# A change to a kernel

A Trainium2 kernel in raw Bass. Each change is traced through the code before it is run; then its result is given, and at the end why.

## The inputs

From the reference program:

~~~python
kernel_name = 'mk_decoder_postln_d2_seqx_r8_2d2056'
~~~

The reference program's inputs, by name, type and shape:

~~~text
x: float32 [2, 512, 128]
ctx_768: float32 [2, 77, 96]
mask_BxS_bf1: bool [2, 512]
mask_BxS2_bf1: bool [2, 77]
L0_attn_w_attn: float32 [128, 384]
L0_attn_w_proj: float32 [128, 128]
L0_xattn_Wq: float32 [128, 128]
L0_xattn_Wk: float32 [96, 128]
L0_xattn_Wv: float32 [96, 128]
L0_xattn_W_film_in: float32 [128, 256]
L0_xattn_b_film_in: float32 [256]
L0_xattn_W_film_out: float32 [128, 256]
L0_xattn_b_film_out: float32 [256]
L0_xattn_g_norm_in: float32 [128]
L0_xattn_b_norm_in: float32 [128]
L0_xattn_g_norm_out: float32 [128]
L0_xattn_b_norm_out: float32 [128]
L0_xattn_g_ffn: float32 [128]
L0_xattn_b_ffn: float32 [128]
L0_xattn_W1: float32 [128, 512]
L0_xattn_b1: float32 [512]
L0_xattn_W2: float32 [512, 128]
L0_xattn_b2: float32 [128]
L0_xattn_log_dt: float32 [128]
L0_xattn_A_re: float32 [128, 64]
L0_xattn_A_im: float32 [128, 64]
L0_xattn_C_re: float32 [128, 64]
L0_xattn_C_im: float32 [128, 64]
L0_xattn_D_skip: float32 [128]
L0_xattn_mod_gate: float32 []
L0_ffn_sim_matrix: float32 [128, 16]
L0_ffn_gates: float32 [16]
L0_ffn_q_proj: float32 [16, 128, 64]
L0_ffn_k_proj: float32 [16, 128, 64]
L0_ffn_v_proj: float32 [16, 128, 64]
L0_ffn_o_proj: float32 [16, 64, 128]
L1_attn_Wq: float32 [64, 128]
L1_attn_Wk: float32 [64, 128]
L1_attn_Wv: float32 [64, 128]
L1_attn_Qc: float32 [8, 64, 64]
L1_attn_Vc: float32 [8, 64, 128]
L1_attn_Wa_w: float32 [512, 128]
L1_attn_Wa_b: float32 [512]
L1_attn_Wo: float32 [128, 1024]
L1_attn_gamma: float32 [128]
L1_attn_beta: float32 [128]
L1_xattn_Wq: float32 [128, 128]
L1_xattn_bq: float32 [128]
L1_xattn_Wk: float32 [96, 128]
L1_xattn_bk: float32 [128]
L1_xattn_Wv: float32 [96, 128]
L1_xattn_bv: float32 [128]
L1_xattn_Wo: float32 [128, 128]
L1_xattn_bo: float32 [128]
L1_ffn_Wg: float32 [128, 16]
L1_ffn_W1: float32 [16, 128, 256]
L1_ffn_b1: float32 [16, 256]
L1_ffn_W11: float32 [16, 128, 256]
L1_ffn_b11: float32 [16, 256]
L1_ffn_W2: float32 [16, 256, 128]
L1_ffn_b2: float32 [16, 128]
L1_ffn_Ws1: float32 [128, 512]
L1_ffn_bs1: float32 [512]
L1_ffn_Ws11: float32 [128, 512]
L1_ffn_bs11: float32 [512]
L1_ffn_Ws2: float32 [512, 128]
L1_ffn_bs2: float32 [128]
~~~

## The kernel

This version passes the check below. Parts that the changes do not touch are left out, as marked.

~~~python
from contextlib import ExitStack
import numpy as np
import concourse.bass as bass
from concourse import mybir
F32 = mybir.dt.float32
BF16 = mybir.dt.bfloat16
U8 = mybir.dt.uint8
U32 = mybir.dt.uint32
ALU = mybir.AluOpType
ACT = mybir.ActivationFunctionType
AX = mybir.AxisListType
P = 128
B, T, C = 2, 512, 128
NT = B * T // P
HT = NT // B
BANKS = 8
F32R = mybir.dt.float32r
VERY_LOW = -3.0e38
def spread(ap, axis, shape):
    return ap.unsqueeze(axis).broadcast_to(shape)
# ... lines 21 to 24 left out
        ins = pe.matmul(out, weights[w], data[d], start=(start and n == 0),
                        stop=(stop and n == 2), **kw)
# ... lines 27 to 33 left out
        self.eng, self.sem, self.n = eng, sem, start
    def mark(self, ins):
        ins.then_inc(self.sem, 1)
        self.n += 1
    def wait(self):
        self.eng.wait_ge(self.sem, self.n)
# ... lines 40 to 44 left out
        self.ps, self.filled, self.drained, self.use = ps, filled, drained, use
# ... lines 46 to 48 left out
    def ready(self, eng):
        eng.wait_ge(self.filled, self.use)
    def taken(self, eng):
        eng.wait_ge(self.drained, self.use)
class Ring:
    def __init__(self, core):
        self.core, self.uses = core, [0] * BANKS
# ... lines 56 to 68 left out
        self.filled = [self.sem(f"bank{k}_filled") for k in range(BANKS)]
        self.drained = [self.sem(f"bank{k}_drained") for k in range(BANKS)]
        self.ring = Ring(self)
# ... lines 72 to 78 left out
    def sem(self, name):
        return self.ctx.enter_context(self.nc.semaphore(name))
# ... lines 81 to 95 left out
        for group, dst, src in self.to_load:
# ... lines 97 to 104 left out
        self.core, self.at, self.end = core, at, end
# ... lines 106 to 112 left out
        self.core.tiles[name] = self(name, shape, dt)
# ... lines 114 to 116 left out
        self.core = core
# ... lines 118 to 127 left out
        self.core = core
# ... lines 129 to 137 left out
    def dve(self, dve, step, src, dst, eps=1e-5, ready=None):
        k = self.on_dve % 2
        self.on_dve += 1
        var, root, square = self.var[:, k], self.root[:, k], self.square[:, k]
        for i in range(HT):
            step.mark(dve.bn_stats(self.stats[:, k, i], src[:, i]))
        step.wait()
        for i in range(HT):
            step.mark(dve.bn_aggr(self.mean_var[:, k, i], self.stats[:, k, i]))
        step.wait()
        dve.tensor_scalar(var, self.mean_var[:, k, :, 1], eps, None, ALU.add).then_inc(self.variance_ready, 1)
        dve.wait_ge(self.root_ready, self.on_dve)
        step(dve.tensor_tensor(square, root, root, ALU.mult))
        step(dve.scalar_tensor_tensor(square, square, -0.5, var, ALU.mult, ALU.mult))
        step(dve.scalar_tensor_tensor(root, square, 1.5, root, ALU.add, ALU.mult))
        for i in range(HT):
            ins = dve.tensor_scalar(dst[:, i], src[:, i], self.mean_var[:, k, i, 0:1], root[:, i:i + 1],
                                    ALU.subtract, ALU.mult)
            if ready is None:
                step.mark(ins)
            else:
                ins.then_inc(ready, 1)
# ... lines 160 to 162 left out
    def act(self, act, step):
        k = self.on_act % 2
        self.on_act += 1
        act.wait_ge(self.variance_ready, self.on_act)
        step(act.activation(self.log[:, k], self.var[:, k], ACT.Ln))
        act.activation(self.root[:, k], self.log[:, k], ACT.Exp, scale=-0.5).then_inc(self.root_ready, 1)
# ... lines 169 to 173 left out
def load_all(core, x):
# ... lines 175 to 192 left out
    core.ident16, core.bias16 = (core.tile(n, [P, P], BF16) for n in ("ident16", "bias16"))
    core.size = core.tile("x_size", [P, NT + NE])
    core.gates = core.nc.dram_tensor("ea_gates", [NE, B, T], F32, kind="Internal").ap()
    core.rounded, core.w_split = core.sem("ea_operands_rounded"), core.sem("ea_weights_split")
    named = [p for p in plan if p[0] != "x"]
    for group, name, shape, dt, _ in named:
        if name in KEPT:
            core.resident(name, shape or list(io[name].shape), dt)
    core.experts_at = core.room("experts_room", EXPERTS_ROOM, core.experts)
    core.first_at = core.room("first_room", FIRST_ROOM, core.early)
    core.first = Region(core, core.first_at, core.first_at + FIRST_ROOM)
    for group, name, shape, dt, _ in named:
# ... lines 205 to 210 left out
    core.to_load_first = [p for p in plan if p[0] == "ssk"]
    core.to_load = [p for p in plan if p[0] != "ssk"]
def load_waves(core, waves, experts):
    io = core.io
    core.waves_to_load = send(core, [("kernel_dft", whole(waves.resident(n, [P, LT, T])), io[n].rearrange("(l p) f -> p l f", p=P))
                for n in ("cos_lag", "sin_lag")])
    experts.resident("w_qkv", list(io["w_qkv"].shape))
    experts.resident("w_o", [P, NE // 2, P])
    core.experts_to_load = send(core, [("ea", whole(core.tiles["w_qkv"]), io["w_qkv"]),
                ("ea", whole(core.tiles["w_o"]), io["w_o"].rearrange("(j e) d c -> (e d) j c", e=2))])
def whole(tile):
    return tile[tuple(slice(None) for _ in tile.shape)]
def late(core, plan, group, name, shape=None, dt=F32, src=None):
# ... lines 224 to 240 left out
    plan.append(("em", whole(core.tiles["em_causal"]), io["causal"]))
    core.slots = core.nc.dram_tensor("em_slots", [SLOTS * P, ROW], F32, kind="Internal").ap()
    core.results = core.nc.dram_tensor("em_results", [(2 * NT + SLOTS) * P, P], F32, kind="Internal").ap()
    core.pool_dma = [core.sem(f"em_pool_dma{n}_landed") for n in range(NT)]
# ... lines 245 to 250 left out
            plan.append(("em", core.tiles[name][:, units], io[name][:, units]))
# ... lines 252 to 254 left out
    for group, _, _ in plan:
        counts[group] = counts.get(group, 0) + 16
    for group, n in counts.items():
        core.loaded[group] = (core.sem(f"{group}_loaded"), n)
    return plan
def linear_attention(core, sb, kernel, x, out):
    H, D = 16, C // 16
    STRIPS, SH = 4, 4
    SW = P // STRIPS
    DIAG = SW + D
    def sem(name):
        return core.sem("lin_" + name)
# ... lines 267 to 270 left out
    qT = sb("lin_qT", [P, NT, P])
# ... lines 272 to 275 left out
    ones = sb("lin_ones", [P, P])
# ... lines 277 to 279 left out
    exp_of = sb("lin_exp_of", [P, 2, 512])
    relu_of = sb("lin_relu_of", [P, 2, 512])
    q_strip = sb("lin_q_strip", [P, 2, SH, P])
    scores = sb("lin_scores", [P, 2, STRIPS, SH, P])
# ... lines 284 to 286 left out
    features = []
# ... lines 288 to 300 left out
    for stage, g in order():
        plan += [f"{n[:2]}{g}{n[2:]}" if stage == "features" else f"{n}{g}" for n in stage_banks[stage]]
    ring = core.ring.plan(plan, range(STRIPS, BANKS - 1))
    running = core.bank[BANKS - 1][:, 0:2 * P]
    scored = core.banks[:, 0:STRIPS, :].rearrange("p r (j t) -> p r j t", j=SH)
# ... lines 306 to 312 stand in the diff
    scores_ready, scores_masked = sem("scores_ready"), sem("scores_masked")
# ... lines 314 to 318 left out
    def half(b):
        return slice(HT * b, HT * b + HT)
# ... lines 321 to 324 left out
    def tensor(pe):
        core.wait_loaded(pe, "x", "lin")
        def project_features(b):
# ... lines 328 to 337 left out
            for half in range(2):
                s = ring[f"ks{b}{half}"]
                s.claim(pe)
                for i in range(2):
                    ins = pe.matmul(s.ps[:, 2 * i * P:2 * (i + 1) * P], xT[:, 2 * half + i], w_attn[:, P:3 * P],
# ... lines 343 to 349 stand in the diff
            for r in range(STRIPS):
                pe.matmul(core.bank[r][:, :], kT[strip(r), g], q_strip[strip(r), g % 2], start=True,
                          stop=True).then_inc(scores_ready, 1)
        def gather(g):
# ... lines 354 to 356 left out
            if g == 0:
# ... lines 358 to 364 stand in the diff
                pe.matmul(running[:, 0:P], k_rows[:, g], v_diagonal(g), start=first, stop=False,
                          skip_group_check=True)
                pe.matmul(running[:, P:2 * P], k_rows[:, g], ones[:, :], start=False, stop=True,
# ... lines 368 to 390 left out
    def scalar(act):
        def features_of(b):
            s = ring[f"xT{b}"]
            s.ready(act)
            act.copy(xT[:, :], s.ps[:, :]).then_inc(s.drained, 1)
            if b == 0:
                load_exp_and_log(act)
            for n in range(4 * b, 4 * b + 4):
                name, _, _ = features[n]
# ... lines 400 to 406 stand in the diff
                w = 512 if name[1] != "s" else 2 * P
                act.activation(exp_of[:, n % 2, 0:w], src, ACT.Exp).then_inc(elu_exp, 1)
                ins = act.activation(relu_of[:, n % 2, 0:w], src, ACT.Relu)
                if name[1] != "s":
                    ins.then_inc(s.drained, 1)
                else:
                    ins.then_inc(k_rows_relu, 1)
                    act.wait_ge(pads_ready, 2)
                    g = HT * b + 2 * (int(name[3]))
                    for i in range(2):
                        ins = act.copy(v_diagonal(g + i),
                                       s.ps[:, (2 * i + 1) * P:(2 * i + 2) * P].rearrange(
# ... lines 419 to 425 stand in the diff
            pool.wait_ge(pads_ready, 2)
            pool.memset(diagonal(one_pad[:, :]), 1.0).then_inc(pads_ready, 1)
# ... lines 428 to 440 stand in the diff
            dve.tensor_reduce(strip_head[:, :], head_of[:, :].rearrange("p (r j) -> p j r", r=STRIPS), AX.X,
                              ALU.add).then_inc(heads_ready, 1)
            for side in range(2):
                step.mark(dve.tensor_copy(same_head[:, side].rearrange("p (h d) -> p h d", h=H),
                                          spread(head_of[:, :], 2, [P, H, D])))
            step.wait()
        def features_of(b):
            for n in range(4 * b, 4 * b + 4):
                name, dst, _ = features[n]
                dve.wait_ge(elu_exp, n + 1)
                if name[1] != "s":
                    ring[name].taken(dve)
                    w = 512
                else:
                    dve.wait_ge(k_rows_relu, 2 * b + n % 4 - 1)
# ... lines 456 to 462 stand in the diff
                ring[f"y{g - 2}"].ready(dve)
            dve.tensor_tensor(scores[:, g % 2].rearrange("p r j t -> p (r j) t"),
                              scored.rearrange("p r j t -> p (r j) t"),
                              spread(causal[:, :], 1, [P, H, P]), ALU.mult).then_inc(scores_masked, 1)
# ... lines 467 to 488 left out
        def norm(b):
# ... lines 490 to 493 left out
NMODE, HD2, G = 64, 32, 77
LA, LB = 32, 16
# ... lines 496 to 499 left out
class StateSpaceKernel:
    def __init__(self, core, region):
        def sb(name, shape, dt=F32):
            return region("ssk_" + name, shape, dt)
        def sem(name):
            return core.sem("ssk_" + name)
        self.core, self.t = core, core.tiles
        self.wave = [sb(f"near_wave{n}", [P, P, LB]) for n in range(2)]
        self.angle = sb("far_angle", [P, P, LA])
# ... lines 509 to 511 left out
        self.small = [sb(f"small{n}", [P, P]) for n in range(10)]
        self.round = sb("round", [P, 1])
        self.far = self.t["far"]
# ... lines 515 to 522 left out
        self.fractions, self.sines = sem("fractions"), sem("sines")
        self.sizes = sem("sizes")
        self.weights_ready = sem("weights_ready")
        self.near_done, self.far_done = core.sem("near_done"), core.sem("far_done")
        self.taps_out, self.taps_in = core.sem("taps_out"), core.sem("taps_in")
    def half(self, n):
        return slice(n * P // 2, (n + 1) * P // 2)
    def turn_of(self, which, n):
        return 2 * (which == "far") + n + 1
# ... lines 532 to 535 left out
        for group, dst, src in self.core.to_load_first:
# ... lines 537 to 544 left out
    def small_waves(self, act):
        small, turn = self.small, float(2 * np.pi)
# ... lines 547 to 552 left out
    def near_turns(self, act, n):
        act.wait_ge(self.turn_ready, 1)
        for b in range(LB):
            act.activation(self.wave[n][:, :, b], self.turn[:, :], ACT.Identity, scale=float(b),
                           bias=self.t["ssk_phase"][:, 1 + n:2 + n]).then_inc(self.angles, 1)
    def far_turns(self, act):
        for a in range(LA):
            act.activation(self.angle[:, :, a], self.turn[:, :], ACT.Identity, scale=float(LB * a),
                           bias=self.t["ssk_phase"][:, 0:1]).then_inc(self.angles, 1)
    def wholes(self, act, which, n):
        act.wait_ge(self.round_ready, 1)
        act.wait_ge(self.angles, LB * (n + 1) if which == "near" else 2 * LB + LA)
        if which == "far":
            act.wait_ge(self.fractions, self.turn_of("near", n))
        act.activation(self.whole[n], self.flat(which, n), ACT.Identity, bias=self.round[:, 0:1]
                       ).then_inc(self.whole_ready, 1)
    def fraction(self, dve, which, n):
        dve.wait_ge(self.whole_ready, self.turn_of(which, n))
# ... lines 571 to 573 left out
    def sine(self, act, which, n):
        x = self.flat(which, n)
        act.wait_ge(self.fractions, self.turn_of(which, n))
        act.activation(x, x, ACT.Sin, scale=-float(2 * np.pi)).then_inc(self.sines, 1)
    def near_sizes_of(self, act):
        act.wait_ge(self.z_ready, 1)
        for b in range(LB):
            act.activation(self.near[:, :, b], self.zr[:, :], ACT.Exp, scale=float(b)).then_inc(self.sizes, 1)
    def far_sizes_of(self, act, lags):
        act.wait_ge(self.fractions, self.turn_of("far", 1))
        for a in lags:
            act.activation(self.far[:, :, a], self.zr[:, :], ACT.Exp, scale=float(LB * a)
                           ).then_inc(self.sizes, 1)
    def turns(self, dve, step):
        are, aim = self.t["modes"][:, 0], self.t["modes"][:, 1]
        turn, small = self.turn[:, :], self.small
        self.core.wait_loaded(dve, "ssk")
        dve.wait_ge(self.dt_ready, 1)
        dve.tensor_tensor(self.zr[:, :], self.dt[:, :], are, ALU.mult).then_inc(self.z_ready, 1)
# ... lines 593 to 596 left out
        dve.tensor_tensor(small[1][:, :], turn, small[4][:, :], ALU.subtract).then_inc(self.small_fraction, 1)
    def steps_to_weights(self, dve, step):
# ... lines 599 to 601 left out
        th, sin, half, em, cm, re, im, nr, ni, q = (self.small[n][:, :] for n in (0, 2, 3, 4, 5, 6, 7, 8, 9, 1))
# ... lines 603 to 609 left out
        step(dve.tensor_tensor(nr, cre, re, ALU.mult))
        step(dve.tensor_tensor(q, cim, im, ALU.mult))
        step(dve.tensor_tensor(nr, nr, q, ALU.subtract))
# ... lines 613 to 625 stand in the diff
        dve.scalar_tensor_tensor(cm, cm, 2.0, re, ALU.mult, ALU.mult).then_inc(self.weights_ready, 1)
        step(dve.tensor_tensor(em, ni, are, ALU.mult))
# ... lines 628 to 634 stand in the diff
        pool.wait_ge(self.weights_ready, 2)
        pool.wait_ge(self.sines, self.turn_of("near", 1))
# ... lines 637 to 640 left out
        step.wait()
        for d in parts:
            w = [x[:, d] for x in self.wave]
            step.mark(pool.tensor_tensor(w[0], w[0], w[1], ALU.add))
        step.wait()
# ... lines 646 to 660 stand in the diff
                                self.near[:, 32 * j + d], start=True, stop=True, skip_group_check=True)
# ... lines 662 to 671 left out
def cross_attention_ssm(core, x, x_ready, out):
    nc = core.nc
    t = core.tiles
    H = 4
    sb, late = core.first, core.tail
    def sem(name):
        return core.sem("xa_" + name)
    ident = t["ident"]
    rows = {n: t["rows"][:, a:b] for n, (a, b) in core.rows.items()}
    bias = {n: t["cols"][:, a:b] for n, (a, b) in core.cols.items()}
    xT = sb("xa_xT", [P, HT, P])
# ... lines 683 to 689 stand in the diff
    left = sb("xa_left", [P, 2, H, G])
    top = sb("xa_top", [P, 2, 4, H, 8])
    prob = sb("xa_prob", [P, 2, H, G])
    total = sb("xa_total", [P, 2, H])
# ... lines 694 to 699 stand in the diff
        late.resident(name, [P, LT, P])
    meanT = late("xa_meanT", [G, NT, P])
    cT = late("xa_cT", [P, NT, P])
    film = late("xa_film", [P, NT, 4, P])
# ... lines 704 to 714 left out
    ring = core.ring.plan(plan, range(6))
# ... lines 716 to 725 left out
    ring.update(core.ring.plan([n for stage, b in order[2:] for n in work[b][stage]], (3, 4, 5, 6, 0, 1, 2, 7)))
    consts_ready, ones_ready = sem("consts_ready"), sem("ones_ready")
    selected, shifted = sem("selected"), sem("shifted")
    exps = sem("exps")
    mean_ready = sem("mean_ready")
# ... lines 731 to 737 stand in the diff
    part_ready, y_ready = sem("part_ready"), sem("y_ready")
# ... lines 739 to 741 left out
    def half(b):
        return slice(HT * b, HT * b + HT)
# ... lines 744 to 749 left out
    def tensor(pe):
        def consts():
# ... lines 752 to 765 left out
            pe.matmul(s.ps[:, :], ones[:, :], t["film_bias"][:, :], start=True, stop=True).then_inc(s.filled, 1)
        def queries(b):
# ... lines 768 to 777 left out
        def score(g):
# ... lines 779 to 788 stand in the diff
            s.claim(pe)
            for n, name in enumerate(("g_ffn", "b_ffn")):
                ins = pe.matmul(s.ps[:, n:n + 1], rows[name][0:1, :], ones[:, 0:1], start=True, stop=True,
# ... lines 792 to 800 left out
        def kernel_of():
            core.wait_loaded(pe, "kernel_dft")
            pe.wait_ge(core.kernel.taps_in, 16)
# ... lines 804 to 811 left out
        def mean_of(b):
# ... lines 813 to 816 left out
                ins = pe.transpose(s.ps[0:G, i * P:(i + 1) * P], mean[:, HT * b + i], ident[:, :])
# ... lines 818 to 823 stand in the diff
            pe.matmul(s.ps[:, :], v[:, b], meanT[:, half(b)], start=True, stop=True).then_inc(s.filled, 1)
            s.taken(pe)
# ... lines 826 to 833 stand in the diff
            for name, w in ((f"xr{b}", t["cos_half"]), (f"xi{b}", t["sin_half"])):
# ... lines 835 to 881 left out
    def scalar(act, step):
        def move(name, dst, src=None):
            s = ring[name]
            s.ready(act)
            act.copy(dst, s.ps[:, :] if src is None else src(s)).then_inc(s.drained, 1)
        def values():
            move("values", v[:, :, :], lambda s: s.ps[0:G, 0:B * P])
# ... lines 889 to 900 stand in the diff
            if b == 0:
                ring["b1"].taken(act)
            for j in range(4):
                s = ring[f"up{b}{j}"]
                s.ready(act)
                act.activation(up[:, j, half(b)], s.ps[:, :].rearrange("p (i t) -> p i t", i=HT), ACT.Gelu,
                               bias=b1[:, j:j + 1]).then_inc(s.drained, 1)
        def taps():
            move("taps", lags[:, :, :], lambda s: s.ps[:, :].rearrange("p (d b) -> p b d", b=LB))
        def columns_of():
            move("norm_cols", norm_cols[:, :], lambda s: s.ps[:, 0:2])
            ring["norm_cols"].taken(act)
            act.mul(w1[:, :], t["xa_w1"][:, :], norm_cols[:, 0:1]).then_inc(w1_ready, 1)
# ... lines 914 to 919 left out
        def round_experts():
            core.wait_loaded(act, "ea_small", "ea")
            act.copy(core.ident16[:, :], ident[:, :]).then_inc(core.rounded, 1)
# ... lines 923 to 931 stand in the diff
            if g >= 2:
                pool.wait_ge(mean_ready, g - 1)
            pool.tensor_tensor(prob[:, k], score[:, k], spread(top[:, k, 0, :, 0], 2, [P, H, G]),
                               ALU.subtract).then_inc(shifted, 1)
        def weigh(g):
# ... lines 937 to 940 left out
        def average(g):
# ... lines 942 to 946 left out
        def scale(b):
            hb = half(b)
            filmed(pool, b)
            pool.wait_ge(normed, b + 1)
            step(pool.tensor_tensor(u[:, hb], u[:, hb], film[:, hb, 0], ALU.mult))
            pool.tensor_tensor(u[:, hb], u[:, hb], film[:, hb, 1], ALU.add).then_inc(u_ready, 1)
        def skip(b):
# ... lines 954 to 958 left out
            pool.tensor_tensor(film[:, hb, 3], film[:, hb, 3], x[:, hb], ALU.add).then_inc(carried_ready, 1)
# ... lines 960 to 965 left out
        def move_bias(b):
            pool.wait_ge(x_ready, HT * (b + 1))
            pool.tensor_tensor(x_bias[:, half(b)], x[:, half(b)], spread(rows["b_out"], 1, [P, HT, P]),
                               ALU.add).then_inc(x_bias_ready, 1)
        def split_experts(n):
# ... lines 971 to 996 stand in the diff
                    if r:
                        dve.wait_ge(step.sem, step.n - (H - 1))
                    step.mark(dve.max(top[:, k, r, hh], src[:, k, hh]))
                for hh in range(H):
                    dve.wait_ge(step.sem, step.n - (H - 1))
# ... lines 1002 to 1016 left out
        def film_of(b):
            for g in range(HT * b, HT * b + HT):
                s = ring[f"film{g}"]
                s.ready(dve)
                dve.scalar_tensor_tensor(film[:, g].rearrange("p k c -> p (k c)"), s.ps[:, :],
                                         rows["mod_gate"],
                                         film_const[:, :, :, :].rearrange("p o k c -> p (o k c)"),
                                         ALU.mult, ALU.add).then_inc(s.drained, 1)
        def scale(b):
            hb = half(b)
            filmed(dve, b)
            dve.wait_ge(normed, b + 1)
            step(dve.tensor_tensor(u[:, hb], u[:, hb], film[:, hb, 0], ALU.mult))
            dve.tensor_tensor(u[:, hb], u[:, hb], film[:, hb, 1], ALU.add).then_inc(u_ready, 1)
# ... lines 1031 to 1044 left out
        def combine(b):
            dve.wait_ge(part_ready, 2 * b + 2)
            dve.tensor_tensor(yr[:, :], part[0][:, :], part[1][:, :], ALU.subtract).then_inc(y_ready, 1)
# ... lines 1048 to 1051 left out
        def modulate(b):
# ... lines 1053 to 1061 left out
            dve.tensor_tensor(xt[:, hb], xt[:, hb], film[:, hb, 3], ALU.add).then_inc(xt_ready, 1)
# ... lines 1063 to 1065 left out
        def finish(b):
# ... lines 1067 to 1074 left out
            step.wait()
# ... lines 1076 to 1084 left out
        def setup():
# ... lines 1086 to 1088 left out
            for b in range(B):
# ... lines 1090 to 1098 stand in the diff
            s = ring["consts"]
            s.ready(dve)
            const = s.ps[:, :].rearrange("p (o k c) -> p o k c", o=2, k=2)
            step.mark(dve.tensor_scalar(film_const[:, :, 0], const[:, :, 0], rows["mod_gate"], 1.0, ALU.mult,
                                        ALU.add))
            dve.tensor_scalar(film_const[:, :, 1], const[:, :, 1], rows["mod_gate"], None, ALU.mult
                              ).then_inc(s.drained, 1)
            s.taken(dve)
            step.wait()
        def move_b1():
            s = ring["b1"]
            s.ready(dve)
            dve.tensor_tensor(b1[:, :], s.ps[:, 0:4], bias["xa_b1"], ALU.add).then_inc(s.drained, 1)
        def begin():
            dve.memset(ones[:, :], 1.0).then_inc(ones_ready, 1)
# ... lines 1114 to 1117 left out
def first_layers(core, x, mid, out):
    nc = core.nc
    lin_at = core.first.end - LIN_ROOM
    core.tail = Region(core, lin_at, core.first.end)
    experts = Region(core, core.experts_at, core.experts_at + EXPERTS_ROOM)
    kernel = core.kernel = StateSpaceKernel(core, experts)
# ... lines 1124 to 1126 left out
    core.w_high, core.w_low = (high_and_low(f"w_qkv_{n}", [P, NE // 2, 3 * HD], F32R) for n in ("high", "low"))
    lin = linear_attention(core, Region(core, lin_at, core.first.end), kernel, x, mid)
    ssm = cross_attention_ssm(core, mid, lin["ready"], out)
    assert core.first.at <= lin_at
    with nc.Block() as block:
        @block.sync
        def _(sp):
            core.issue_loads(sp)
            sp.wait_ge(kernel.near_done, 4)
# ... lines 1136 to 1142 stand in the diff
        def _(pe):
            one, two = lin["tensor"](pe), ssm["tensor"](pe)
            for stage, g in lin["order"]():
# ... lines 1146 to 1148 left out
            for g in range(HT):
                two["score"](g)
            two["queries"](1)
            two["taps"]()
            two["columns"]()
            two["score"](4)
            two["mean"](0)
            two["film"](0)
            two["score"](5)
            two["kernel"]()
            two["score"](6)
            two["forth"](0)
            two["score"](7)
            two["back"](0)
            two["mean"](1)
            two["film"](1)
            two["up"](0)
# ... lines 1166 to 1172 left out
        def _(act):
            step = core.steps(act, "act")
            one, two = lin["scalar"](act), ssm["scalar"](act, step)
# ... lines 1176 to 1181 left out
            for n in range(2):
                kernel.near_turns(act, n)
                kernel.wholes(act, "near", n)
            kernel.far_turns(act)
# ... lines 1186 to 1192 stand in the diff
                    kernel.sine(act, which, n)
            load_exp_and_log(act)
            kernel.far_sizes_of(act, range(0, LA // 2))
# ... lines 1196 to 1215 stand in the diff
            core.norm.act(act, step)
            two["context"](1)
            two["turned"](0)
# ... lines 1219 to 1225 left out
            for _ in range(2 * B - 1):
                core.norm.act(act, step)
            core.keep("act", step)
# ... lines 1229 to 1246 stand in the diff
                if g + 1 == HT:
                    two["shift"](HT)
            two["skip"](1)
# ... lines 1250 to 1257 left out
        def _(dve):
            step = core.steps(dve, "dve")
            one, two = lin["vector"](dve, step), ssm["vector"](dve, step)
            kernel.turns(dve, step)
            one["heads"]()
# ... lines 1263 to 1275 stand in the diff
                elif g in (4, 5):
# ... lines 1277 to 1290 stand in the diff
            two["select"](2)
# ... lines 1292 to 1294 left out
            two["b1"]()
# ... lines 1296 to 1302 stand in the diff
            two["invert"](5)
# ... lines 1304 to 1318 left out
            step.wait()
            core.keep("dve", step)
NE, HD = 16, 64
def expert_attention(core, x, out):
    nc = core.nc
    t = core.tiles
    with ExitStack() as ctx:
        def sb(name, shape, dt=F32):
            return core.tile("ea_" + name, shape, dt, ctx)
        def sem(name):
            return ctx.enter_context(nc.semaphore("ea_" + name))
        ident = t["ident"]
        rows = {n: t["rows"][:, a:b] for n, (a, b) in core.rows.items()}
# ... lines 1332 to 1338 left out
        ones = sb("ones", [P, P])
# ... lines 1340 to 1343 left out
        scale = sb("scale", [P, NT, NE])
# ... lines 1345 to 1358 left out
        qT, kT = sb("qT", [HD, NT, P]), sb("kT", [HD, NT, P])
# ... lines 1360 to 1368 left out
        ring = core.ring.plan(["xT0", "size", "xT1", "logit"], range(4, BANKS))
# ... lines 1370 to 1387 left out
        def half(b):
            return slice(HT * b, HT * b + HT)
        keep_busy = KeepBusy(core, 4)
        with nc.Block() as block:
            @block.sync
            def _(sp):
# ... lines 1394 to 1398 left out
                for b in range(B):
                    for n in range(2):
                        one = core.gates[n:NE:2, b, :]
# ... lines 1402 to 1404 left out
            def _(pe):
# ... lines 1406 to 1446 left out
                def score(g):
# ... lines 1448 to 1779 left out
NP = NH // 2
# ... lines 1781 to 1783 left out
BEFORE, WHOLE, AFTER, OWN, NSC = 0, NB, NB + 1, 2 * NB + 1, 3 * NB + 1
# ... lines 1785 to 1788 left out
        def sb(name, shape, dt=F32):
            return core.tile("ga_" + name, shape, dt, ctx)
        def sem(name):
            return ctx.enter_context(nc.semaphore("ga_" + name))
        ident = t["ident"]
        rows = {n: t["rows"][:, a:b] for n, (a, b) in core.rows.items()}
# ... lines 1795 to 1802 left out
        ones = sb("ones", [P, P])
# ... lines 1804 to 1813 left out
        scale_log, scale = two("scale_log", NP, NSC), sb("scale", [P, 3, NP, NSC])
        k_rows = two("k_rows", NP, P)
        scores = two("scores", 2, NP, P)
# ... lines 1817 to 1837 left out
        ring = core.ring.plan(plan, range(BANKS))
# ... lines 1839 to 1854 left out
        def half(b):
            return slice(HT * b, HT * b + HT)
# ... lines 1857 to 2280 left out
def cross_attention(core, x, out):
    nc = core.nc
    t = core.tiles
    H, D = 16, C // 16
    CLAMP = 10000.0
    AHEAD = 4
    STRIPS, SH = 4, 4
    SW = P // STRIPS
    with ExitStack() as ctx:
        def sb(name, shape, dt=F32):
            return core.tile("ca_" + name, shape, dt, ctx)
        def sem(name):
            return ctx.enter_context(nc.semaphore("ca_" + name))
        ident = t["ident"]
        rows = {n: t["rows"][:, a:b] for n, (a, b) in core.rows.items()}
        bias = {n: t["cols"][:, a:b] for n, (a, b) in core.cols.items()}
        xT = sb("xT", [P, NT, P])
        qT = sb("qT", [P, NT, P])
# ... lines 2299 to 2324 left out
        ring = core.ring.plan(plan, range(STRIPS, BANKS))
        core.slots_cleared = core.sem("slots_cleared")
# ... lines 2327 to 2331 left out
        shifted, exps = sem("shifted"), sem("exps")
        x_bias_ready = sem("x_bias_ready")
        def half(b):
            return slice(HT * b, HT * b + HT)
# ... lines 2336 to 2551 left out
HE = 256
# ... lines 2553 to 2560 left out
def expert_mlp(core, x, out):
    nc = core.nc
    t = core.tiles
    with ExitStack() as ctx:
        def sb(name, shape, dt=F32):
            return core.tile("em_" + name, shape, dt, ctx)
        def sem(name):
            return ctx.enter_context(nc.semaphore("em_" + name))
        ident = t["ident"]
        rows = {n: t["rows"][:, a:b] for n, (a, b) in core.rows.items()}
# ... lines 2571 to 2575 left out
        ones = sb("ones", [P, P])
# ... lines 2577 to 2603 left out
        NS, NW, NY = 4, 3, NT
# ... lines 2605 to 2607 left out
        weights = sb("weights", [P, NW, 2, HE])
# ... lines 2609 to 2628 left out
        ring = core.ring.plan(plan, range(BANKS))
        ones_ready = sem("ones_ready")
        shifted, exps = sem("shifted"), sem("exps")
# ... lines 2632 to 2639 left out
        weights_ready = [sem(f"weights{k}_ready") for k in range(2)]
        back_loaded = [sem(f"back{b}_loaded") for b in range(B)]
        def half(b):
            return slice(HT * b, HT * b + HT)
# ... lines 2644 to 2987 left out
                def move(n):
                    s = ring[f"down{n}"]
                    s.ready(dve)
                    if n >= NY:
                        stored(dve, n - NY)
                    dve.tensor_copy(y_slot[:, n % NY], s.ps[:, 0:P]).then_inc(s.drained, 1)
# ... lines 2994 to 3036 left out
    for n, _ in names:
# ... lines 3038 to 3042 left out
        core = Core(nc, ctx, io)
        core.result, core.stored = out, core.sem("stored")
        core.norm = Norm(core)
        core.rows, core.cols = places(ROWS, ROW_SIZE, P), places(COLS, COL_SIZE, 1)
        x = [core.tile(f"x{n}", [P, NT, P]) for n in range(2)]
        core.experts = ctx.enter_context(ExitStack())
        core.early = ctx.enter_context(ExitStack())
# ... lines 3050 to 3136 left out
~~~

## The check

Each version is built for the chip and then run in the instruction-level simulator with its race detector on. The run must end, and the outputs must be finite and agree with the reference within bounds. A version can fail by a data race, a semaphore race, a deadlock, NaN or inf, wrong values, a read of memory that it has not written, or a refusal by the build. The simulator fills memory that was never written with NaN and refuses most reads of bytes that still belong to an earlier tile.

## Change 1, to the kernel above

~~~diff
--- before.py
+++ after.py
@@ -306,7 +306,7 @@
     pads_ready = sem("pads_ready")
     elu_exp = sem("elu_exp")
     k_rows_relu = sem("k_rows_relu")
-    elu_done = sem("elu_done")
+    elu_done = [sem(f"elu{b}_done") for b in range(B)]
     v_ready = sem("v_ready")
     heads_ready = sem("heads_ready")
     strip_ready = sem("strip_ready")
@@ -343,7 +343,7 @@
                                     start=True, stop=True)
                 ins.then_inc(s.filled, 1)
         def score(g):
-            pe.wait_ge(elu_done, 4 * (g // HT) + 2)
+            pe.wait_ge(elu_done[g // HT], 2)
             pe.wait_ge(strip_ready, g + 1)
             if g:
                 pe.wait_ge(scores_masked, g)
@@ -358,7 +358,7 @@
                 pe.wait_ge(pads_ready, 5)
             pe.wait_ge(v_ready, g // 2 + 1)
             ring[f"ks{g // HT}{g % HT // 2}"].taken(pe)
-            pe.wait_ge(elu_done, 4 * (g // HT) + 4)
+            pe.wait_ge(elu_done[g // HT], 4)
             if not last:
                 if g == HT:
                     pe.wait_ge(state_ready, HT - 1)
@@ -400,7 +400,7 @@
                 s = ring[name]
                 s.ready(act)
                 if n >= 2:
-                    act.wait_ge(elu_done, n - 1)
+                    act.wait_ge(elu_done[(n - 2) // 4], (n - 2) % 4 + 1)
                 src = s.ps[:, :]
                 if name[1] == "s":
                     src = s.ps[:, :].rearrange("p (i n) -> p i n", i=2)[:, :, 0:P]
@@ -419,7 +419,7 @@
                                            "p (r j d) -> p r j d", r=STRIPS, j=SH))
                         ins.then_inc(v_ready if i == 0 else s.drained, 1)
         return {"features": features_of}
-    def gpsimd(pool):
+    def gpsimd(pool, step):
         def pads():
             pool.memset(v_pad[:, :, :, :], 0.0).then_inc(pads_ready, 1)
             pool.memset(one_pad[:, :], 0.0).then_inc(pads_ready, 1)
@@ -428,13 +428,28 @@
             pool.memset(ones[:, :], 1.0).then_inc(pads_ready, 1)
             pool.memset(tiny[:, :], 1e-6).then_inc(pads_ready, 1)
             pool.wait_ge(heads_ready, 1)
+        def features_of(b):
+            for n in range(4 * b, 4 * b + 4):
+                name, dst, _ = features[n]
+                pool.wait_ge(elu_exp, n + 1)
+                if name[1] != "s":
+                    ring[name].taken(pool)
+                    w = 512
+                else:
+                    pool.wait_ge(k_rows_relu, 2 * b + n % 4 - 1)
+                    w = 2 * P
+                e = exp_of[:, n % 2, 0:w]
+                step(pool.tensor_scalar(e, e, 1.0, None, ALU.min))
+                pool.tensor_tensor(dst, e.rearrange("p (a c) -> p a c", c=P),
+                                   relu_of[:, n % 2, 0:w].rearrange("p (a c) -> p a c", c=P),
+                                   ALU.add).then_inc(elu_done[1], 1)
         def strips(g):
-            pool.wait_ge(elu_done, 4 * (g // HT) + 1)
+            pool.wait_ge(elu_done[g // HT], 1)
             if g >= 2:
                 pool.wait_ge(scores_ready, STRIPS * (g - 1))
             pool.tensor_tensor(q_strip[:, g % 2], spread(qT[:, g], 1, [P, SH, P]),
                                spread(strip_head[:, :], 2, [P, SH, P]), ALU.mult).then_inc(strip_ready, 1)
-        return {"pads": pads, "strips": strips}
+        return {"pads": pads, "strips": strips, "features": features_of}
     def vector(dve, step):
         def heads():
             core.wait_loaded(dve, "x", "lin")
@@ -456,7 +471,7 @@
                     w = 2 * P
                 dve.scalar_tensor_tensor(dst, exp_of[:, n % 2, 0:w].rearrange("p (a c) -> p a c", c=P), 1.0,
                                          relu_of[:, n % 2, 0:w].rearrange("p (a c) -> p a c", c=P),
-                                         ALU.min, ALU.add).then_inc(elu_done, 1)
+                                         ALU.min, ALU.add).then_inc(elu_done[0], 1)
         def mask(g):
             dve.wait_ge(scores_ready, STRIPS * (g + 1))
             if g >= 2:
@@ -613,13 +628,16 @@
         step(dve.tensor_tensor(ni, cre, im, ALU.mult))
         step(dve.tensor_tensor(q, cim, re, ALU.mult))
         step(dve.tensor_tensor(ni, ni, q, ALU.add))
-    def weights(self, dve, step):
+    def sizes_inverted(self, dve, step):
         are, aim = (self.t["modes"][:, n] for n in (0, 1))
-        em, cm, re, im, nr, ni, q = (self.small[n][:, :] for n in (4, 5, 6, 7, 8, 9, 1))
+        re, im = (self.small[n][:, :] for n in (6, 7))
         step(dve.tensor_tensor(re, are, are, ALU.mult))
         step(dve.tensor_tensor(im, aim, aim, ALU.mult))
         step(dve.tensor_tensor(re, re, im, ALU.add))
         step(dve.reciprocal(re, re))
+    def weights(self, dve, step):
+        are, aim = (self.t["modes"][:, n] for n in (0, 1))
+        em, cm, re, nr, ni, q = (self.small[n][:, :] for n in (4, 5, 6, 8, 9, 1))
         step(dve.tensor_tensor(cm, nr, are, ALU.mult))
         step(dve.tensor_tensor(q, ni, aim, ALU.mult))
         step(dve.tensor_tensor(cm, cm, q, ALU.add))
@@ -628,7 +646,6 @@
         step(dve.tensor_tensor(q, nr, aim, ALU.mult))
         step(dve.tensor_tensor(em, em, q, ALU.subtract))
         dve.scalar_tensor_tensor(em, em, 2.0, re, ALU.mult, ALU.mult).then_inc(self.weights_ready, 1)
-        dve.wait_ge(self.weights_ready, 2)
     def near_product(self, pool, step):
         parts = [slice(32 * j, 32 * j + 32) for j in range(4)]
         shape = [P, 32, LB]
@@ -646,15 +663,16 @@
         pool.wait_ge(self.sizes, LB)
         for d in parts:
             pool.tensor_tensor(self.near[:, d], self.wave[0][:, d], self.near[:, d], ALU.mult).then_inc(self.near_done, 1)
-    def far_product(self, dve, n):
-        dve.wait_ge(self.sines, self.turn_of("far", n))
-        dve.wait_ge(self.sizes, LB + LA)
-        far = self.far[:, self.half(n)]
-        dve.tensor_tensor(far, self.angle[:, self.half(n)], far, ALU.mult).then_inc(self.far_done, 1)
+    def far_product(self, pool):
+        pool.wait_ge(self.sines, self.turn_of("far", 1))
+        pool.wait_ge(self.sizes, LB + LA)
+        for j in range(8):
+            d = slice(16 * j, 16 * j + 16)
+            pool.tensor_tensor(self.far[:, d], self.angle[:, d], self.far[:, d], ALU.mult).then_inc(self.far_done, 1)
     def multiply(self, pe, slot):
         slot.claim(pe)
         pe.wait_ge(self.near_done, 4)
-        pe.wait_ge(self.far_done, 2)
+        pe.wait_ge(self.far_done, 8)
         for d in range(P // 4):
             for j in range(4):
                 ins = pe.matmul(slot.ps[32 * j:32 * j + LA, d * LB:(d + 1) * LB], self.far[:, 32 * j + d],
@@ -683,7 +701,7 @@
     qT = sb("xa_qT", [P, HT, P])
     k_wide = sb("xa_k_wide", [P, B, H, G])
     v = sb("xa_v", [G, B, P])
-    mask_bias = sb("xa_mask_bias", [P, B, G])
+    mask_row = sb("xa_mask_row", [1, B, G])
     text_weight = sb("xa_text_weight", [P, NT])
     ones = sb("xa_ones", [1, P])
     score = sb("xa_score", [P, 2, H, G])
@@ -694,6 +712,7 @@
     mean = sb("xa_mean", [P, NT, G])
     u = sb("xa_u", [P, NT, P])
     film_const = sb("xa_film_const", [P, 2, 2, P])
+    film_row = film_const[0:1].rearrange("p o k c -> p (o k c)")
     norm_cols = sb("xa_norm_cols", [P, 2])
     b1 = sb("xa_b1_moved", [P, 4])
     for name in ("taps", "kernel_re", "kernel_im"):
@@ -731,7 +750,7 @@
     weighed, total_ready = sem("weighed"), sem("total_ready")
     w1_ready = sem("w1_ready")
     carried_ready = sem("carried_ready")
-    normed = sem("normed")
+    unit_ready, normed = sem("unit_ready"), sem("normed")
     u_ready = sem("u_ready")
     x_bias_ready = sem("x_bias_ready")
     skip_ready = sem("skip_ready")
@@ -779,10 +798,11 @@
             ring[f"q{g // HT}"].taken(pe)
             if g == 0:
                 ring["keys"].taken(pe)
-                pe.wait_ge(consts_ready, 1)
+                pe.wait_ge(consts_ready, 2)
             s = ring[f"s{g}"]
             s.claim(pe)
-            pe.matmul(s.ps[:, 0:H * G], qT[:, g % HT], k_wide[:, g // HT], start=True,
+            pe.matmul(s.ps[:, 0:H * G], qT[:, g % HT], k_wide[:, g // HT], start=True, stop=False)
+            pe.matmul(s.ps[:, 0:H * G], ones[:, :], spread(mask_row[0:1, g // HT], 1, [1, H, G]), start=False,
                       stop=True).then_inc(s.filled, 1)
         def columns_of():
             s = ring["norm_cols"]
@@ -818,6 +838,7 @@
             ins.then_inc(s.filled, 1)
         def film_of(b):
             ring["values"].taken(pe)
+            ring["consts"].taken(pe)
             ring[f"meanT{b}"].taken(pe)
             s = ring[f"c{b}"]
             s.claim(pe)
@@ -826,8 +847,10 @@
             for g in range(HT * b, HT * b + HT):
                 s = ring[f"film{g}"]
                 s.claim(pe)
-                pe.matmul(s.ps[:, :], cT[:, g], t["xa_wfilm"][:, :], start=True,
-                          stop=True).then_inc(s.filled, 1)
+                ins = pe.matmul(s.ps[:, :], cT[:, g], t["xa_wfilm"][:, :], start=True, stop=(b == 1))
+                if b == 0:
+                    ins = pe.matmul(s.ps[:, :], ones[:, :], film_row, start=False, stop=True)
+                ins.then_inc(s.filled, 1)
         def forth(b):
             core.wait_loaded(pe, "dft")
             pe.wait_ge(u_ready, b + 1)
@@ -889,12 +912,24 @@
         def queries(b):
             move(f"xT{b}", xT[:, :])
             move(f"q{b}", qT[:, :])
+        def scores(g):
+            if g >= 2:
+                act.wait_ge(shifted, g - 1)
+            move(f"s{g}", score[:, g % 2], lambda s: s.ps[:, 0:H * G].rearrange("p (h g) -> p h g", h=H))
         def exp(g):
             act.wait_ge(shifted, g + 1)
             act.activation(prob[:, g % 2], prob[:, g % 2], ACT.Exp).then_inc(exps, 1)
         def context(b):
             move(f"meanT{b}", meanT[:, half(b)], lambda s: s.ps[0:G, :])
-            move(f"c{b}", cT[:, half(b)])
+            if b:
+                move("c1", cT[:, half(1)])
+            else:
+                s = ring["c0"]
+                s.ready(act)
+                act.mul(cT[:, half(0)], s.ps[:, :], rows["mod_gate"]).then_inc(s.drained, 1)
+        def film_of(b):
+            for g in range(HT * b, HT * b + HT):
+                move(f"film{g}", film[:, g].rearrange("p k c -> p (k c)"))
         def turned(b):
             move(f"hT{b}", hT[:, half(b)])
         def gelu(b):
@@ -923,9 +958,14 @@
             act.copy(core.bias16[:, :], t["causal_bias"][:, :]).then_inc(core.rounded, 1)
             for n in range(3):
                 act.copy(columns(core.w_high, n), columns(t["w_qkv"], 3 + n)).then_inc(core.rounded, 1)
-        return {"values": values, "queries": queries, "exp": exp, "context": context, "turned": turned, "gelu": gelu,
+        return {"values": values, "queries": queries, "scores": scores, "exp": exp, "context": context, "film": film_of, "turned": turned, "gelu": gelu,
                 "taps": taps, "columns": columns_of, "kernel": kernel_of, "round": round_experts}
     def gpsimd(pool, step):
+        def affine(b):
+            pool.wait_ge(unit_ready, HT * (b + 1))
+            step(pool.tensor_tensor(u[:, half(b)], u[:, half(b)], spread(rows["g_in"], 1, [P, HT, P]), ALU.mult))
+            pool.tensor_tensor(u[:, half(b)], u[:, half(b)], spread(rows["b_in"], 1, [P, HT, P]),
+                               ALU.add).then_inc(normed, 1)
         def shift(g):
             k = g % 2
             pool.wait_ge(selected, g + 1)
@@ -971,26 +1011,15 @@
             pool.wait_ge(core.rounded, n + 3)
             low_part(pool, columns(core.w_low, n), columns(t["w_qkv"], 3 + n), columns(core.w_high, n)
                      ).then_inc(core.w_split, 1)
-        return {"shift": shift, "weigh": weigh, "average": average, "scale": scale, "skip": skip, "bias": move_bias,
+        return {"affine": affine, "shift": shift, "weigh": weigh, "average": average, "scale": scale, "skip": skip, "bias": move_bias,
                 "add_bias": add_bias, "split": split_experts}
     def vector(dve, step):
         def norm_in(b):
             dve.wait_ge(x_ready, HT * (b + 1))
-            core.norm.dve(dve, step, x[:, half(b)], u[:, half(b)])
-            step.wait()
-            step(dve.tensor_tensor(u[:, half(b)], u[:, half(b)], spread(rows["g_in"], 1, [P, HT, P]),
-                                   ALU.mult))
-            dve.tensor_tensor(u[:, half(b)], u[:, half(b)], spread(rows["b_in"], 1, [P, HT, P]),
-                              ALU.add).then_inc(normed, 1)
+            core.norm.dve(dve, step, x[:, half(b)], u[:, half(b)], ready=unit_ready)
         def select(g):
             k = g % 2
-            s = ring[f"s{g}"]
-            s.ready(dve)
-            if g >= 2:
-                dve.wait_ge(shifted, g - 1)
-            dve.tensor_tensor(score[:, k], s.ps[:, 0:H * G].rearrange("p (h g) -> p h g", h=H),
-                              spread(mask_bias[:, g // HT], 1, [P, H, G]), ALU.add).then_inc(s.drained, 1)
-            s.taken(dve)
+            ring[f"s{g}"].taken(dve)
             for r in range(K_TOP // 8):
                 src = left if r else score
                 for hh in range(H):
@@ -1090,9 +1119,9 @@
                 dve.tensor_tensor(k_wide[:, b], spread(s.ps[:, b * G:(b + 1) * G], 1, [P, H, G]),
                                   spread(t["head4_of"][:, :], 2, [P, H, G]), ALU.mult
                                   ).then_inc(consts_ready if b else s.drained, 1)
-            step(dve.tensor_copy(mask_bias[:, :, :], t["mask_ctx"][:, :, :]))
-            step.mark(dve.tensor_scalar(mask_bias[:, :, :], mask_bias[:, :, :], 1.0, -VERY_LOW, ALU.subtract,
-                                        ALU.mult))
+            step(dve.tensor_copy(mask_row[:, :, :], t["mask_ctx"][0:1, :, :]))
+            dve.tensor_scalar(mask_row[:, :, :], mask_row[:, :, :], 1.0, -VERY_LOW, ALU.subtract,
+                              ALU.mult).then_inc(consts_ready, 1)
             step(dve.tensor_copy(text_weight[:, :], t["mask_text"][:, :]))
             step.mark(dve.tensor_scalar(text_weight[:, :], text_weight[:, :], 1.0 / H, None, ALU.mult))
             step.mark(dve.memset(total[:, :, :], 0.0))
@@ -1136,7 +1165,7 @@
             for group, dst, src in core.waves_to_load:
                 sp.dma_start(dst, src).then_inc(core.loaded[group][0], 16)
             ssm["sync"](sp)
-            sp.wait_ge(kernel.far_done, 2)
+            sp.wait_ge(kernel.far_done, 8)
             for group, dst, src in core.experts_to_load:
                 sp.dma_start(dst, src).then_inc(core.loaded[group][0], 16)
         @block.tensor
@@ -1186,7 +1215,6 @@
             for n in range(2):
                 kernel.wholes(act, "far", n)
             kernel.near_sizes_of(act)
-            core.norm.act(act, step)
             kernel.load_waves(act)
             for which in ("near", "far"):
                 for n in range(2):
@@ -1196,20 +1224,30 @@
             core.norm.act(act, step)
             kernel.far_sizes_of(act, range(LA // 2, LA))
             core.norm.act(act, step)
+            core.norm.act(act, step)
             two["values"]()
             two["queries"](0)
+            two["scores"](0)
+            two["scores"](1)
+            two["queries"](1)
             two["exp"](0)
-            two["queries"](1)
+            two["scores"](2)
             two["exp"](1)
+            two["scores"](3)
             two["taps"]()
             two["columns"]()
             two["exp"](2)
+            two["scores"](4)
             two["exp"](3)
+            two["scores"](5)
             two["context"](0)
             core.norm.act(act, step)
+            two["film"](0)
             two["exp"](4)
+            two["scores"](6)
             two["kernel"]()
             two["exp"](5)
+            two["scores"](7)
             two["exp"](6)
             two["round"]()
             two["exp"](7)
@@ -1229,18 +1267,23 @@
         @block.gpsimd
         def _(pool):
             step = core.steps(pool, "pool")
-            one, two = lin["gpsimd"](pool), ssm["gpsimd"](pool, step)
+            one, two = lin["gpsimd"](pool, step), ssm["gpsimd"](pool, step)
             kernel.constants(pool)
             one["pads"]()
             for g in range(NT):
                 one["strips"](g)
+                if g == 1:
+                    one["features"](1)
             kernel.near_product(pool, step)
+            kernel.far_product(pool)
+            two["affine"](0)
             two["shift"](0)
             for g in range(NT):
                 two["weigh"](g)
                 if g == HT:
                     two["scale"](0)
                     two["skip"](0)
+                    two["affine"](1)
                 if g + 1 < NT and g + 1 != HT:
                     two["shift"](g + 1)
                 two["average"](g)
@@ -1263,13 +1306,15 @@
             kernel.steps_to_weights(dve, step)
             one["features"](0)
             one["mask"](0)
-            kernel.weights(dve, step)
-            one["features"](1)
             two["begin"]()
             for g in range(NT):
                 one["carry"](g)
                 if g + 1 < NT:
                     one["mask"](g + 1)
+                if g == 0:
+                    kernel.sizes_inverted(dve, step)
+                elif g == 1:
+                    kernel.weights(dve, step)
                 one["divide"](g)
                 if g in (1, 2):
                     kernel.fraction(dve, "near", g - 1)
@@ -1277,14 +1322,12 @@
                     kernel.fraction(dve, "far", g - 4)
                 if g:
                     one["add"](g - 1)
-                if g == 5:
+                if g == 6:
                     one["norm"](0)
             one["add"](NT - 1)
             one["norm"](1)
             two["setup"]()
             two["norm_in"](0)
-            for n in range(2):
-                kernel.far_product(dve, n)
             two["select"](0)
             two["select"](1)
             two["invert"](0)
@@ -1296,7 +1339,6 @@
             two["invert"](3)
             two["select"](4)
             two["norm_in"](1)
-            two["film"](0)
             two["select"](5)
             two["invert"](4)
             two["select"](6)
~~~

### Trace

1. Inventory, in diff order.
   - `elu_done` becomes a list of two semaphores. PE `score`/`gather`, ACT `features_of` and Pool `strips` index it.
   - Pool gains `features_of`, which runs batch 1's ELU on `exp_of`/`relu_of`. DVE keeps batch 0.
   - `weights` splits into `sizes_inverted` (small 6, 7) and `weights`. The DVE wait on `weights_ready` goes.
   - `far_product` moves to Pool in 8 pieces; PE and SP waits become 8.
   - `mask_bias` becomes `mask_row` [1,B,G], added by a K=1 matmul. `consts_ready` is waited at 2.
   - `film_row` is partition 0 of `film_const`. Film 0 is finished on PE, with `cT` scaled by `mod_gate`.
   - ACT gains `scores` and `film`; Pool gains `affine`; `unit_ready` is new; DVE `norm_in` and `select` shrink.
   - The ACT, Pool and DVE call lists are reordered. The PE call list is in no hunk.

2. ELU split: can the `exp_of` slots be overwritten early? For n=2 ACT waits `elu_done[0]` at 1; n=4 gives index 0, count 3; n=5 gives index 0, count 4; n=6 gives index 1, count 1; n=7 gives index 1, count 2. Each is the consumer of n-2. DVE increments only index 0 and Pool only index 1, so no wait mixes two engines. On Pool, `step(pool.tensor_scalar(e, e, 1.0, ...))` waits before the add. The add reads after `elu_exp` n+1 and after either the bank's `taken` or `k_rows_relu` (n=6: 2+2-1 = 3; n=7: 4). All operands are SBUF, which Pool may touch.

3. Can Pool stall in `features(1)`, which sits before `strips(2)`? PE `score(2)` needs `strip_ready` 3, so PE must reach batch 1's features before `score(2)`. The order generator is left out. In the passing version DVE ran `features(1)` before `mask(1)`, while `score(2)` waits for `scores_masked` 2, which is `mask(1)`. That version ends, so PE's features(1) lies before `score(2)`. `strips(0)` and `strips(1)` precede the Pool call, so `score(1)` is served as well.

4. `sizes_inverted` at g=0 and `weights` at g=1: `re` is small[6], written through `step` before `weights` reads it. `nr`, `ni` (8, 9) stay from `steps_to_weights`. The removed DVE wait guarded no printed read; Pool keeps `pool.wait_ge(self.weights_ready, 2)`.

5. Far product on Pool: 8 pieces of 16 cover 128 rows, and both consumers wait for 8. It waits for sines 4 and sizes 16+32 = 48. The last 16 sizes follow ACT's first norm, fed by DVE `norm(0)` at g=6. ACT's far sines need the fractions of g=4 and 5, which DVE issues earlier. Pool has finished all strips before it blocks here, so the chain moves. Norm calls on ACT before `values` are three before and three after, matching `norm(0)`, `norm(1)`, `norm_in(0)`.

6. Mask row: `tensor_copy` goes through `step`, then `tensor_scalar` increments `consts_ready` to 2, which `score(0)` awaits. Shapes: `ones` [1,128] as stationary and [1,4,77] as moving yield [128,308], one bank (1232 bytes). The first matmul starts the group and the second accumulates, as the Trainium skill's PSUM page describes for a first matmul and its followers. A mask of 0 gives -3e38, finite.

7. Film 0: `film_const` is written by two DVE instructions, and only the second increments `drained`. Is the first covered for PE? `setup` ends in `step.wait()` before any `select`. `mean(0)` on PE depends on Pool work that starts with `pool.wait_ge(selected, ...)`. The first write is therefore ordered through `meanT0`.

8. ACT `scores`: for g=2 it waits for `shifted` 1, so Pool has read slot 0, and `shift(0)` itself waited for `selected` 1. Whether `weigh` also reads `score` stands in left-out lines. `select` begins with `ring[f"s{g}"].taken(dve)`, which follows the ACT copy.

9. Affine: `unit_ready` at 4 and 8 counts the four normalise instructions per batch. `normed` then rises 1, 2, as `scale` expects.

10. New ACT order against the untouched PE order.
    - PE: `score(0..3)`, `queries(1)`, `taps`, `columns`, `score(4)`, `mean(0)`, `film(0)`, `score(5)`, `kernel`, `score(6)`, ...
    - ACT: `scores(0)`, `scores(1)`, `queries(1)`, `exp(0)`, `scores(2)`, `exp(1)`, `scores(3)`, `taps`, `columns`, `exp(2)`, `scores(4)`, `exp(3)`, `scores(5)`, `context(0)`, norm, `film(0)`, ...

11. First trips: `scores(0)` and `scores(1)` have fills issued early on PE. `queries(1)` on ACT precedes `scores(2)`, while PE fills s2 and s3 before xT1. The first plan has six banks, though its entry order is left out, so nothing printed blocks it. `scores(4)` follows `columns` on ACT, and `score(4)` follows `columns` on PE: matched.

12. Does `scores(5)` match too? On ACT, `move("s5", ...)` begins with `s.ready(act)`, a wait on `filled` of s5's bank at its own use number. That increment comes from the mask matmul of PE `score(5)`. PE reaches `score(5)` only after `film(0)`.

13. PE `film_of(0)` contains `ring[f"meanT{b}"].taken(pe)`, a wait for `drained` of meanT0. The printed drain is `move(f"meanT{b}", meanT[:, half(b)], ...)` in ACT `context(0)`. ACT issues `context(0)` after `scores(5)`. So:
    - ACT at `scores(5)` waits for PE `score(5)`;
    - PE at `film(0)` waits for ACT `context(0)`.

    Each instruction stands behind the other's waiter on an in-order queue.

14. Could either wait be met otherwise? The `filled` and `drained` counts are per bank and per use. No other engine's printed code copies meanT0 out, and `score(5)` is PE's only fill of s5. In the old code DVE, not ACT, drained s5, so ACT went from `exp(3)` straight to `context(0)`. No timing breaks the new cycle. DVE then stands in `norm_in(1)` waiting for ACT's fourth norm, and Pool stops for want of later selects.

15. Remaining: ACT `film(0)` after the norm and `scores(6)` before `kernel` would need the same comparison, but they lie behind the stall. The `mod_gate` scaling of `cT` plus the constant row equals the old expression.

16. Weighing: the races examined close at printed waits. The hidden readers of `score` are only a possibility. The PE/ACT cycle between `film(0)` and `scores(5)` is certain on every schedule, so the forecast is that the version hangs with PE waiting for meanT0 to drain and ACT waiting for s5 to fill.

Verdict before the run: it deadlocks (chance of passing: 3 in 100).

### Result

The version deadlocked.

~~~text
DeadlockException: Deadlock detected!
simulate(): machine quiescent with 29 timeline(s) still parked — deadlock:
  core 0 I-1388: parked on SemWait { wait: SyncWait { sync_type: semaphore, id: 100, ant_name: Some("bank0_filled"), wait_mode: sem_ge_imm, wait_value: Some(3), wait_reg: None }, receive_overhead_ns: 8 }
  core 0 I-1622: parked on SemWait { wait: SyncWait { sync_type: semaphore, id: 166, ant_name: Some("xa_exps"), wait_mode: sem_ge_imm, wait_value: Some(5), wait_reg: None }, receive_overhead_ns: 35 }
[cut]
~~~

## Trying a fix

Steps 12 to 14 found it: `bank0_filled` at 3 is likely `scores(5)`, and `xa_exps` at 5 likely Pool's `weigh(4)`, behind `exp(4)`; the list is cut. ACT must drain in PE's order, so `scores(5)` follows `film(0)`, and `scores(6)`, likewise out of order, follows `kernel`.

~~~diff
--- before.py
+++ after.py
@@ -1240,11 +1240,11 @@
             two["scores"](4)
             two["exp"](3)
-            two["scores"](5)
             two["context"](0)
             core.norm.act(act, step)
             two["film"](0)
+            two["scores"](5)
             two["exp"](4)
+            two["kernel"]()
             two["scores"](6)
-            two["kernel"]()
             two["exp"](5)
             two["scores"](7)
~~~

ACT now drains meanT0, c0 and the four film fills before it asks for s5, and the kernel before s6, as PE fills them. `norm_in(1)` needs only s4 and earlier work, so the norm between them is served. No count or buffer size changes. The remaining risk is a race or a bank conflict after the old stall, in left-out lines such as `weigh`, `filmed` or the ring's plan; a pass is likelier than not. Chance of passing: 77 in 100.

The patched version passed the check.

The run confirms the cure, though not on a chip. The patch keeps the change and gives up draining s5 before `context(0)`. "ACT must drain in PE's order" is too strong: `queries(1)` still drains xT1 before s2 and s3, against PE's order, and that passes. Moving `scores(6)` may be more order than needed; no run tested it alone. The bank user rested on left-out lines. Reordering PE's list is another possible place.

## Why change 1 failed

Two in-order queues stop for good when each has the other's awaited increment behind its own wait. That comes from the code's waits plus queue order. The Trainium skill's page on PSUM states a strict FIFO for ScalarE and program order for matmuls, so a chip would hang too. Before the change DVE `select(5)` drained s5, so ACT could reach `context(0)` under the same PE order.

The trace in hindsight. The forecast was right. Steps 12 and 13 decided it by matching `scores(5)` against `film(0)`, and step 14 asked whether another engine could meet either wait.

Step 14 is false where it says "Pool stops for want of later selects". DVE issues `select(4)` before `norm_in(1)`, and s4 is drained by then, so Pool can pass `shift(4)`. It stops for want of `exp(4)`.

Step 8's doubt about `weigh` and step 11's bank order rested on left-out lines. The pass shows no fault reported for either with the same lines. Step 15 left `scores(6)` against `kernel` uncompared; the patched version moves that call too, so no run shows whether the failing order there would have held.

To carry over. When draining a PSUM bank moves from one engine to another, merge the new drainer's call list with the matmul engine's list, and check that no fill it awaits stands behind a wait on a drain it issues later.
